# A change to a kernel

A Trainium2 kernel in raw Bass for eight cores. Each change is traced through the code before it is run; then its result is given, and at the end why.

## The inputs

From the reference program:

~~~python
kernel_name = 'mk_seq_postln_d1_jaxref_1024_22cbdc'
def setup_inputs(seed: int = 0):
    np.random.seed(seed)
    _w = jnp.asarray
    def _L0_attn_setup():
        import jax, jax.numpy as jnp
        import numpy as np
        DIM = 1024
        NUM_HEADS = 16
        NUM_GROUPS = 8
        def grouped_linear(x, w, b):
            B, N, Cin = x.shape
            G = w.shape[0]
            xg = x.reshape(B, N, G, Cin // G)
            out = jnp.einsum('bngi,gio->bngo', xg, w)
            out = out.reshape(B, N, -1)
            if b is not None:
                out = out + b
            return out
        key = jax.random.key(seed)
        k1, k2, k3, k4 = jax.random.split(key, 4)
        G = NUM_GROUPS
        x = jax.random.normal(k1, (2, 2048, DIM), dtype=jnp.float32)
        w_qkv = jax.random.normal(k2, (G, DIM // G, 3 * DIM // G), dtype=jnp.float32) * (DIM // G) ** (-0.5)
        w_proj = jax.random.normal(k3, (G, DIM // G, DIM // G), dtype=jnp.float32) * (DIM // G) ** (-0.5)
        b_proj = jax.random.normal(k4, (DIM,), dtype=jnp.float32) * 0.02
        return {'x': x, 'w_qkv': w_qkv, 'w_proj': w_proj, 'b_proj': b_proj}
    _L0_attn_in = _L0_attn_setup()
    def _L0_ffn_setup():
        import jax, jax.numpy as jnp
        import numpy as np
        HIDDEN = 1024
        INNER = 4096
        def _weight_quant(w):
            scale = 1.0 / jnp.clip(jnp.mean(jnp.abs(w)), 1e-05)
            wq = jnp.clip(jnp.round(w * scale), -1.0, 1.0) / scale
            return w + jax.lax.stop_gradient(wq - w)
        def _act_quant(x):
            scale = 127.0 / jnp.clip(jnp.max(jnp.abs(x), axis=-1, keepdims=True), 1e-05)
            xq = jnp.clip(jnp.round(x * scale), -128.0, 127.0) / scale
            return x + jax.lax.stop_gradient(xq - x)
        def _bitlinear(x, w):
            return jnp.einsum('bsi,oi->bso', _act_quant(x), _weight_quant(w))
        key = jax.random.key(seed)
        k0, k1, k2, k3 = jax.random.split(key, 4)
        x = jax.random.normal(k0, (4, 2048, HIDDEN), dtype=jnp.float32)
        w_gate = jax.random.normal(k1, (INNER, HIDDEN), dtype=jnp.float32) / np.sqrt(HIDDEN)
        w_up = jax.random.normal(k2, (INNER, HIDDEN), dtype=jnp.float32) / np.sqrt(HIDDEN)
        w_down = jax.random.normal(k3, (HIDDEN, INNER), dtype=jnp.float32) / np.sqrt(INNER)
        return {'x': x, 'w_gate': w_gate, 'w_up': w_up, 'w_down': w_down}
    _L0_ffn_in = _L0_ffn_setup()
    _d = {
        "L0_attn_x": _L0_attn_in["x"],
        "L0_attn_w_qkv": _L0_attn_in["w_qkv"],
        "L0_attn_w_proj": _L0_attn_in["w_proj"],
        "L0_attn_b_proj": _L0_attn_in["b_proj"],
        "L0_ffn_w_gate": _L0_ffn_in["w_gate"],
        "L0_ffn_w_up": _L0_ffn_in["w_up"],
        "L0_ffn_w_down": _L0_ffn_in["w_down"],
    }
    _x0 = _d["L0_attn_x"]
    _d["L0_attn_x"] = jax.random.normal(jax.random.fold_in(jax.random.key(seed), 1), (8, 2048, 1024), dtype=_x0.dtype)
    del _x0
    return _d
~~~

## The kernel

This version passes the check below. Parts that the changes do not touch are left out, as marked.

~~~python
import contextlib
from collections import deque
import numpy as np
import concourse.bass as bass
import concourse.mybir as mybir
from concourse.bass_utils import run_bass_kernel_spmd
F32 = mybir.dt.float32
BF16 = mybir.dt.bfloat16
FP16 = mybir.dt.float16
FP8 = mybir.dt.float8e4
I32 = mybir.dt.int32
I8 = mybir.dt.int8
# ... lines 13 to 17 left out
RND = 1536.0
BASE = 16512
LIMIT = 229344
NSTEP = 512
FIRST_SUM = 14
HALF = NSTEP // 2
PIECES = ((2, 0), (0, 0), (5, 0), (2, 1), (5, 1), (2, 2), (5, 2), (2, 3), (5, 3), (0, 1), (0, 2), (0, 3))
# ... lines 25 to 30 stand in the diff
    return P, qc, kc
class Schedule:
    def __init__(self):
        self.units = []
        self.place = {}
        self.counts = {}
        self.bank_user = {}
        self.slot_user = {}
        self.unit = 0
        self.now = 0
        self.step = 0
        self.later = []
# ... lines 43 to 45 left out
        self.bg = deque()
        self.bg_credit = 0.0
        self.pend = deque()
        self.d_done = 0
        self.pair_i = 0
        self.pairs = [(6, 7)]
        self.loaded = 0
        self.done_loads = set()
        self.slot_load = {}
        self.hold = True
# ... lines 56 to 61 stand in the diff
        self.slots_at_t0 = None
        self.slots_at_d0 = None
        self.make()
    def put(self, *unit):
        self.units.append(unit)
    def count(self, what, key, by=1):
        n = self.counts.get(what, 0)
        self.place[(what, key)] = n
        self.counts[what] = n + by
    def n(self, what, key):
        return self.place[(what, key)] + 1
    def take_bank(self, b, key):
        before = self.bank_user.get(b)
        self.bank_user[b] = key
        return 0 if before is None else self.n("evac", before)
    def weight_order(self):
        order = []
        xgroups = {0: 3, 8: 6, 16: 1, 26: 4, 36: 7}
        sums = [("sum", 1, k) for k in range(32)] + [("sum", 0, k) for k in range(22, 32)]
        ns = 0
        for n, (_, w, k) in enumerate(sums):
# ... lines 83 to 177 left out
        w, k, b, what = self.second.popleft()
# ... lines 179 to 183 left out
    def total(self, w, b):
        key = ("wtot", w)
        free = self.take_bank(b, key)
# ... lines 187 to 199 left out
        while (w, k) not in self.tern:
# ... lines 201 to 207 left out
    def run_later(self, force=False):
        again = True
        while again:
            again = False
            for n, (when, what, x) in enumerate(self.later):
                if force or when <= self.now:
                    self.later.pop(n)
                    if what == "mult":
                        self.count("mult", x)
                        self.put("mult", x)
                    elif self.gu_on:
                        self.totals.append(x)
                    else:
                        self.unit += 1
                        self.total(x, 6 + (self.unit - 1) % 2)
                    again = True
                    break
    def qkv(self, p, what, j):
        key = (p, what, j)
        b = 6 + self.unit % 2
        self.unit += 1
        free = self.take_bank(b, key)
# ... lines 230 to 241 left out
    def att_steps(self):
        i = self.step
        if i >= NSTEP:
            return
        for k in range(2):
            if i + 2 + k < NSTEP:
                self.put("st", i + 2 + k)
        if i >= HALF:
            self.count("pv", i)
            self.place[("pv", i + 1)] = self.place[("pv", i)]
            self.put("pv2", i)
            if i % 16 == 14:
                self.norm(i // 16)
        for k in range(2):
            self.now += 1
            if i < HALF:
                self.count("pv", i + k)
                self.put("pv1", i + k)
                if (i + k) % 16 == 15:
                    self.norm(i // 16)
            self.step += 1
            self.run_later()
            P, qc, kc = step_of(i + k)
            if qc == 0 and kc == 4 and 8 <= P + 1 < 16:
                self.put("pair", P + 1)
# ... lines 267 to 274 left out
    def bgstep(self, us):
        left = us + self.bg_credit
        while self.bg and left > 0:
            cost, *unit = self.bg.popleft()
            left -= cost
            kind, t = unit[0], unit[1]
            if kind == "ln0" or kind == "ln1":
                self.count("lnA", (kind, t), 1 if kind == "ln0" else LN_STATS + 1)
            elif kind == "x0":
                self.count("lnA", (kind, t))
            elif kind == "x1":
                self.count("lnA", (kind, t), 6)
            elif kind == "x2":
                self.count("lnA", (kind, t), 2)
            elif kind == "yn0" or kind == "yn1":
                self.count("lnB", (kind, t), 1 if kind == "yn0" else LN_STATS + 1)
            elif kind == "yn2":
                self.count("lnB", (kind, t))
            elif kind == "hmax":
# ... lines 294 to 303 stand in the diff
    def turn(self):
        while self.pend and self.pend[0][0] < self.d_done + 2:
            t, c = self.pend.popleft()
            self.put("hT", t, c)
            self.hT.add((t, c))
    def proj(self, t, hf):
        key = ("proj", t, hf)
        free = self.take_bank(6 + hf, key)
        self.count("proj", (t, hf))
# ... lines 313 to 316 left out
    def gu(self, t, oc, tick):
# ... lines 318 to 321 left out
        for w, b in ((0, gb), (1, ub)):
            key = ("gu", t, oc, w)
            free = self.take_bank(b, key)
            self.put("gu0", t, oc, w, b, free)
            tick(0.62)
            self.count("gu", (t, oc, w))
            self.count("evac", key)
            self.put("gu1", t, oc, w, b)
            if w == 1:
                self.bg.append((0.7, "hmax", t, oc))
# ... lines 332 to 339 stand in the diff
        self.put("sd", t)
        self.count("sd", t)
        for hf in range(2):
            key = ("down", t, hf)
            free = self.take_bank(pr[hf], key)
            for g in range(8):
                if g == 7:
                    self.count("down", (t, hf))
                    self.count("evac", key)
                self.put("down", t, hf, g, pr[hf], free)
                tick(1.1)
# ... lines 351 to 356 stand in the diff
        self.last_limit = [None] * 4
        self.last_abs = 32
        self.wgen = self.weight_units()
        for n, (g, j) in enumerate(PIECES):
            if n < 2:
                self.count("xcast_v", (g, j))
# ... lines 363 to 378 left out
        for i in range(0, 268, 2):
            P = i // 32
# ... lines 381 to 411 left out
        assert not todo
        while self.bg:
            self.bgstep(1.0)
# ... lines 415 to 428 stand in the diff
            acc[0] += rate
# ... lines 430 to 435 stand in the diff
            if not self.wdone:
                self.credit = min(self.credit + 0.8, 2.0)
                if self.credit > 0:
# ... lines 439 to 455 stand in the diff
                if t + 1 < 16:
                    self.put("xb", t + 1)
                    if t + 2 < 16 and (t + 2) // 8 == t // 8:
                        self.put("at", t + 2)
            elif kind == "GU":
                for oc in range(8):
                    self.need_weights(1, 8 * (oc // 2) + 7)
# ... lines 463 to 468 stand in the diff
                        self.need_weights(2, k)
                    self.slots_at_d0 = dict(self.slot_user)
                self.put("xp", t)
            else:
                while (t, 3) not in self.hT:
                    self.bgstep(1.0)
                self.down(t, tick)
        while self.bg:
# ... lines 477 to 480 left out
    def lacks(self, sem, n):
        if n <= self.value.get(sem.name, 0):
            return False
        self.value[sem.name] = n
        return True
class Signals:
    def __init__(self, ctx, nc):
        def one(name):
            return ctx.enter_context(nc.semaphore(name))
        def some(name, n):
# ... lines 491 to 503 stand in the diff
        self.kl, self.vl, self.ql = some("kl", 2), some("vl", 2), some("ql", 2)
        self.at = some("at", 2)
        self.xb, self.atl, self.xps, self.xqT = some("xb", 2), some("atl", 2), some("xps", 2), some("xqT", 2)
        self.hqT = [some(f"hqT{b}_", 4) for b in range(2)]
        self.y2l, self.yst = some("y2l", 2), some("yst", 2)
def build():
    nc = bass.Bass("TRN2", target_bir_lowering=False)
    ctx = contextlib.ExitStack()
    xT_d = nc.dram_tensor("xT", [8, 128, 2048], F32, kind="ExternalInput")
# ... lines 513 to 516 left out
    w_d = [nc.dram_tensor(n, [32, 128, 1024], F32, kind="ExternalInput")
# ... lines 518 to 524 left out
    off = [BASE]
    def alloc(name, shape, dtype, at=None):
        nbytes = mybir.dt.size(dtype)
        for d in shape[1:]:
            nbytes *= d
        nbytes = (nbytes + 31) // 32 * 32
        if at is None:
            at = off[0]
            off[0] = at + nbytes
        assert at + nbytes <= LIMIT, f"SBUF overflow: {name} {at + nbytes}"
        return nc.alloc_sbuf_tensor_at(name, list(shape), dtype, offset=at), at
    W_sb, W_o = [], []
    for n in ("wgq", "wuq", "wdq"):
        t_, wo = alloc(n, [128, 32, 1024], FP8)
# ... lines 539 to 547 stand in the diff
    AT = [alloc(f"AT{i}", [128, 7, 128], BF16)[0] for i in range(2)]
    blo, _ = alloc("blo", [128, 1024], BF16, at=off[0] - 3584)
    b3, _ = alloc("b3", [128, 1024], BF16)
    onesb, _ = alloc("onesb", [128, 128], BF16)
    wproj_sb, _ = alloc("wproj_sb", [128, 1024], BF16)
    XB = [alloc(f"XB{i}", [128, 1024], F32)[0] for i in range(2)]
    XQ, XQo = alloc("XQ", [128, 1024], BF16)
    XQh, _ = alloc("XQh", [128, 1024], FP16, at=XQo)
    G1 = [alloc(f"G1{i}", [128, 1024], I8)[0] for i in range(4)]
    xqT = []
    for i in range(2):
        t_, o_ = alloc(f"xqT{i}", [128, 8, 128], BF16)
        xqT.append(t_)
        if i == 0:
            QS, _ = alloc("QS", [128, 2, 1024], BF16, at=o_)
# ... lines 563 to 568 left out
    bmid, _ = alloc("bmid", [128, 1024], BF16, at=XQo)
    h_sb, hh_sb, h_o = [], [], []
# ... lines 571 to 575 left out
    wqkv_sb, _ = alloc("wqkv_sb", [128, 3072], BF16, at=h_o[0])
    hqT, hqT_o = [], []
    for i in range(2):
        t_, o_ = alloc(f"hqT{i}", [128, 32, 128], BF16)
        hqT.append(t_)
        hqT_o.append(o_)
    Y2, Y2_o = [], []
    for i in range(2):
# ... lines 584 to 589 stand in the diff
    RC = alloc("RC", [128, 16], F32)[0]
    RS = alloc("RS", [128, 16], F32)[0]
    ones, _ = alloc("ones", [128, 128], F32)
    asum, _ = alloc("asum", [128, 96], F32)
    wst, _ = alloc("wst", [128, 24], F32)
    lnA, _ = alloc("lnA", [128, 32], F32)
    lnB, _ = alloc("lnB", [128, 32], F32)
    tsc, _ = alloc("tsc", [128, 16], F32)
    csc, _ = alloc("csc", [128, 16], F32)
    sdc, _ = alloc("sdc", [128, 16], F32)
    hm, _ = alloc("hm", [128, 32], F32)
# ... lines 601 to 608 left out
    def bank(i, n=1):
        return ps[:, 512 * i: 512 * (i + n)]
    S = Signals(ctx, nc)
# ... lines 612 to 617 left out
    def of_tile(t):
        return 16 * (t // 2 + 1)
    def stored(p):
        return 16 * (p // 2 + 1)
    def rows_stored(P):
        return 16 * (P + 1 - P // 8)
# ... lines 624 to 627 left out
    with nc.Block() as block:
        @block.sync
        def _(e):
# ... lines 631 to 635 left out
            def slot_free(user):
                if user is None:
                    return
                what, key = user
# ... lines 640 to 654 left out
                if what == "wmul_a" and w.lacks(S.wmul_a, v):
                    e.wait_ge(S.wmul_a, v)
                if what == "qkv" and w.lacks(S.qkv, v):
                    e.wait_ge(S.qkv, v)
            for kind, *a in units:
                if kind == "wload":
# ... lines 661 to 663 left out
                    src = xT_d[wi][:, 1024 * k:1024 * k + 1024] if o[0] == "x" else w_d[wi][k]
                    e.dma_start(stage[s][:, :], src).then_inc(S.stg[s], 16)
                elif kind == "xb":
                    t, = a
                    if t >= 2:
                        e.wait_ge(S.lnA, n("lnA", ("x2", t - 2)))
                        e.wait_ge(S.xps[t % 2], of_tile(t - 2))
# ... lines 671 to 681 left out
                        e.wait_ge(S.qst[0], stored(6))
                        e.wait_ge(S.qst[1], stored(7))
                    e.dma_start_transpose(xqT[t % 2][:, :, :], XQ[:, :]).then_inc(S.xqT[t % 2], 16)
                elif kind == "hT":
# ... lines 686 to 692 stand in the diff
                        for s in ((6, 7), (2, 3))[b]:
                            slot_free(plan.slots_at_t0[s])
                    e.dma_start_transpose(hqT[b][:, 8 * c:8 * c + 8, :],
                                          h_sb[b][:, 1024 * c:1024 * c + 1024]).then_inc(S.hqT[b][c], 16)
                elif kind == "xp":
                    t, = a
                    b = t % 2
                    e.wait_ge(S.xps[b], of_tile(t))
                    if t < 2:
                        slot_free(plan.slots_at_d0[t])
                    else:
                        e.wait_ge(S.yst[b], of_tile(t - 2))
                    e.dma_start(Y2[b][:, :], xp_s[128 * t:128 * t + 128, :]).then_inc(S.y2l[b], 16)
                elif kind == "yn2":
                    t, = a
                    e.wait_ge(S.lnB, n("lnB", ("yn2", t)))
                    e.dma_start(y_d[128 * t:128 * t + 128, :], Y2[t % 2][:, :]).then_inc(S.yst[t % 2], 16)
            for b in range(2):
                e.wait_ge(S.yst[b], of_tile(14))
        @block.scalar
        def _(e):
# ... lines 714 to 716 left out
            for i, co in enumerate((1024, 0, 2048)):
                e.copy(wqkv_sb[:, co:co + 256], stage[6][:, 256 * i:256 * i + 256])._wait_ge(
                    S.w0[i], 16).then_inc(S.wcopy, 1)
            blocks = 0
            for kind, *a in units:
                if kind == "st":
                    i, = a
                    e.activation(P_sb[i % 4][:, :], bank(2 * (i % 2), 2), AF.Exp, bias=-C0,
                                 scale=0.125)._wait_ge(S.st, i + 1).then_inc(S.exp, 1)
                elif kind == "wsum" and a[0][1] == 2:
                    o, = a
                    _, _, k, s, _ = o
                    if w.lacks(S.tern, n("tern", (1, 31))):
                        e.wait_ge(S.tern, n("tern", (1, 31)))
# ... lines 731 to 735 left out
                elif kind == "wmul" and a[0][1] == 2:
                    o, b, _, limited, _ = a
                    _, wi, k, s, loaded = o
                    if limited is not None and w.lacks(S.tern, n("tern", limited)):
                        e.wait_ge(S.tern, n("tern", limited))
                    if w.lacks(S.wstat, 5):
                        e.wait_ge(S.wstat, 5)
                    i = e.activation(G1[b][:, :], stage[s][:, :], AF.Identity, bias=0.0, scale=wst[:, 18:19])
# ... lines 744 to 749 stand in the diff
                    blocks += 1
                    if w.lacks(S.lnA, n("lnA", ("x1", t)) + 3):
                        e.wait_ge(S.lnA, n("lnA", ("x1", t)) + 3)
                    if blocks > 2:
                        before = divmod(8 * t + oc - 2, 8)
                        e.wait_ge(S.evac, n("evac", ("gu", *before, 1)))
                    e.activation(T_sb[j][:, :], bank(b), AF.Tanh, bias=0.0, scale=tsc[:, t:t + 1])._wait_ge(
                        S.gu, n("gu", (t, oc, 0))).then_inc(S.tanh, 1)
        @block.vector
        def _(e):
# ... lines 760 to 764 left out
            def rsqrt(ln, var, out, s, v):
                x, y, a = ln[:, var:var + 1], ln[:, out:out + 1], ln[:, out + 1:out + 2]
                xi, yi, ai = x.bitcast(I32), y.bitcast(I32), a.bitcast(I32)
                e.tensor_scalar(x, x, EPS, None, ALU.add)._wait_ge(s, v).then_inc(s, 1)
                e.tensor_scalar(ai, xi, 1, None, ALU.arith_shift_right)._wait_ge(s, v + 1).then_inc(s, 1)
                e.tensor_scalar(yi, ai, -1, 0x5F3759DF, ALU.mult, ALU.add)._wait_ge(s, v + 2).then_inc(s, 1)
                for r in range(3):
                    u = v + 3 + 3 * r
                    e.tensor_scalar(a, y, y, x, ALU.mult, ALU.mult)._wait_ge(s, u).then_inc(s, 1)
                    e.tensor_scalar(a, a, -0.5, 1.5, ALU.mult, ALU.add)._wait_ge(s, u + 1).then_inc(s, 1)
                    e.tensor_scalar(y, y, a, None, ALU.mult)._wait_ge(s, u + 2).then_inc(s, 1)
            blocks = 0
            for kind, *a in units:
                if kind == "qkv":
                    p, what, j, b, _ = a
                    buf = p % 2
                    if what == "v":
                        if p >= 2:
                            if w.lacks(S.pv, n("pv", 32 * (p - 2) + 31)):
                                e.wait_ge(S.pv, n("pv", 32 * (p - 2) + 31))
# ... lines 785 to 802 left out
                    e.tensor_copy(dst, bank(b))._wait_ge(S.qkv, n("qkv", (p, what, j))).then_inc(S.evac, 1)
                elif kind == "bias":
                    e.memset(b3[:, :], 0.0).then_inc(S.bias, 1)
                    e.wait_ge(S.bias0, 16)
                    e.tensor_copy(b3[0:1, :], bf[0:1, :])._wait_ge(S.bias, 1).then_inc(S.bias, 1)
                    e.tensor_tensor(bf[0:1, :], bf[0:1, :], b3[0:1, :], ALU.subtract)._wait_ge(
                        S.bias, 2).then_inc(S.bias, 1)
                    e.tensor_copy(bmid[0:1, :], bf[0:1, :])._wait_ge(S.bias, 3).then_inc(S.bias, 1)
# ... lines 811 to 905 left out
                elif kind == "proj":
                    t, hf, _ = a
                    b = t % 2
                    sl = slice(512 * hf, 512 * hf + 512)
# ... lines 910 to 946 left out
                elif kind == "x2":
                    t, = a
                    v = n("lnA", ("x2", t))
                    if t >= 1:
                        e.wait_ge(S.xqT[(t - 1) % 2], of_tile(t - 1))
                    e.tensor_scalar(XQh[:, :], XB[t % 2][:, :], lnA[:, 19:20], RND, ALU.mult, ALU.add)._wait_ge(
                        S.lnA, n("lnA", ("x1", t)) + 5).then_inc(S.lnA, 1)
                    e.tensor_scalar(XQ[:, :], XQh[:, :], -RND, None, ALU.add)._wait_ge(S.lnA, v).then_inc(S.lnA, 1)
                elif kind == "gu1":
                    t, oc, wi, b = a
                    T = T_sb[blocks % 2]
                    if wi == 0:
                        e.scalar_tensor_tensor(T[:, :], T[:, :], 1.0, bank(b), ALU.add, ALU.mult)._wait_ge(
                            S.tanh, blocks + 1).then_inc(S.evac, 1)
# ... lines 961 to 963 left out
                    if oc == 0 and t >= 2:
                        for c in range(4):
                            e.wait_ge(S.hqT[hb][c], of_tile(t - 2))
                    if oc == 0 and t == 0:
                        e.wait_ge(S.qkv, qkv_all)
                    if oc == 0 and t == 1:
                        for s in (4, 5):
                            what, key = plan.slots_at_t0[s]
                            if what == "wmul_p":
                                e.wait_ge(S.wmul_p, n("wmul_p", key))
                            else:
                                e.wait_ge(S.wmul_v, n("wmul_v", key))
                    if w.lacks(S.evac, n("evac", ("gu", t, oc, 0))):
                        e.wait_ge(S.evac, n("evac", ("gu", t, oc, 0)))
                    e.scalar_tensor_tensor(h_sb[hb][:, 512 * oc:512 * oc + 512], bank(b), csc[:, t:t + 1], T[:, :],
                                           ALU.mult, ALU.mult)._wait_ge(
                        S.gu, n("gu", (t, oc, 1))).then_inc(S.evac, 1)
                elif kind == "hmax":
                    t, oc = a
                    c = 8 * (t % 2) + oc
                    e.tensor_reduce(hm[:, c:c + 1], h_sb[t % 2][:, 512 * oc:512 * oc + 512], AX.X, ALU.max,
                                    apply_absolute_value=True)._wait_ge(
                        S.evac, n("evac", ("gu", t, oc, 1))).then_inc(S.hmax, 1)
                elif kind == "hscale":
# ... lines 988 to 990 left out
                    e.tensor_reduce(hm[:, 16:17], hm[:, c:c + 8], AX.X, ALU.max)._wait_ge(
                        S.hmax, n("hmax", (t, 7))).then_inc(S.hs, 1)
                    e.tensor_scalar(sdc[:, t:t + 1], hm[:, 16:17], 1e-5, None, ALU.max)._wait_ge(
                        S.hs, v).then_inc(S.hs, 1)
                    e.reciprocal(hm[:, 18:19], sdc[:, t:t + 1])._wait_ge(S.hs, v + 1).then_inc(S.hs, 1)
                    e.tensor_scalar(hm[:, 19:20], hm[:, 18:19], 127.0, None, ALU.mult)._wait_ge(
                        S.hs, v + 2).then_inc(S.hs, 1)
                elif kind == "hquant":
                    t, c = a
                    b = t % 2
                    v = n("hq", (t, c))
                    sl = slice(1024 * c, 1024 * c + 1024)
                    i = e.tensor_scalar(hh_sb[b][:, sl], h_sb[b][:, sl], hm[:, 19:20], RND, ALU.mult, ALU.add)
                    if w.lacks(S.hs, n("hs", t) + 3):
                        i._wait_ge(S.hs, n("hs", t) + 3)
# ... lines 1006 to 1011 stand in the diff
                        e.wait_ge(S.wstat, 6)
                    e.tensor_scalar(sdc[:, t:t + 1], sdc[:, t:t + 1], wst[:, 20:21], None, ALU.mult).then_inc(S.sd, 1)
                elif kind == "down" and a[2] == 7:
                    t, hf, _, b, _ = a
                    Y = Y2[t % 2]
                    sl = slice(512 * hf, 512 * hf + 512)
                    if hf == 0:
                        e.wait_ge(S.sd, n("sd", t))
                        e.wait_ge(S.y2l[t % 2], of_tile(t))
                    e.scalar_tensor_tensor(Y[:, sl], bank(b), sdc[:, t:t + 1], Y[:, sl], ALU.mult, ALU.add)._wait_ge(
                        S.down, n("down", (t, hf))).then_inc(S.evac, 1)
                elif kind == "yn0":
                    t, = a
                    e.bn_stats(lnB[:, 0:6], Y2[t % 2][:, 0:512])._wait_ge(
                        S.evac, n("evac", ("down", t, 0))).then_inc(S.lnB, 1)
                elif kind == "yn1":
                    t, = a
                    v = n("lnB", ("yn1", t))
                    e.bn_stats(lnB[:, 6:12], Y2[t % 2][:, 512:1024])._wait_ge(
                        S.evac, n("evac", ("down", t, 1))).then_inc(S.lnB, 1)
                    e.bn_aggr(lnB[:, 12:14], lnB[:, 0:12])._wait_ge(S.lnB, v).then_inc(S.lnB, 1)
                    rsqrt(lnB, 13, 14, S.lnB, v + 1)
                elif kind == "yn2":
                    t, = a
                    Y = Y2[t % 2]
                    e.tensor_scalar(Y[:, :], Y[:, :], lnB[:, 12:13], lnB[:, 14:15], ALU.subtract, ALU.mult)._wait_ge(
                        S.lnB, n("lnB", ("yn1", t)) + LN_STATS).then_inc(S.lnB, 1)
        @block.tensor
        def _(e):
# ... lines 1041 to 1049 left out
            def bank_free(v):
                if w.lacks(S.evac, v):
                    e.wait_ge(S.evac, v)
            for kind, *a in units:
                if kind == "qkv":
                    p, what, j, b, free = a
# ... lines 1056 to 1073 left out
                elif kind == "st":
# ... lines 1075 to 1092 left out
                    for h in range(2):
                        lo = 64 * h
# ... lines 1095 to 1126 left out
                elif kind == "pv2":
# ... lines 1128 to 1151 left out
                    m.then_inc(S.pv, 1)
                elif kind == "wtot":
                    wi, b, free = a
# ... lines 1155 to 1160 left out
                elif kind == "proj":
                    t, hf, free = a
                    b, bk = t % 2, 6 + hf
# ... lines 1164 to 1167 left out
                    if w.lacks(S.atl[b], of_tile(t)):
                        e.wait_ge(S.atl[b], of_tile(t))
# ... lines 1170 to 1175 left out
                    for j in range(4):
                        g = 4 * hf + j
                        src = AT[b][:, g, :] if g < 7 else AO7[:, 128 * (t % 8):128 * (t % 8) + 128]
# ... lines 1179 to 1181 left out
                elif kind == "gu0" or kind == "gu1":
                    t, oc, wi, b = a[:4]
                    half = int(kind == "gu1")
                    q, ol = divmod(oc, 2)
                    if half == 0:
                        if w.lacks(S.xqT[t % 2], of_tile(t)):
                            e.wait_ge(S.xqT[t % 2], of_tile(t))
                        bank_free(a[4])
                    for ic in range(4 * half, 4 * half + 4):
                        if w.lacks(S.tern, n("tern", (wi, 8 * q + ic))):
                            e.wait_ge(S.tern, n("tern", (wi, 8 * q + ic)))
                        m = e.matmul(bank(b), xqT[t % 2][:, ic, :],
                                     W_sb[wi][:, 8 * q + ic, 512 * ol:512 * ol + 512],
# ... lines 1195 to 1204 stand in the diff
                        if w.lacks(S.tern, n("tern", (2, jc))):
                            e.wait_ge(S.tern, n("tern", (2, jc)))
                        m = e.matmul(bank(b), hqT[t % 2][:, jc, :], W_sb[2][:, jc, 512 * hf:512 * hf + 512],
                                     start=(jc == 0), stop=(jc == 31))
                    if g == 7:
                        m.then_inc(S.down, 1)
        @block.gpsimd
        def _(e):
# ... lines 1213 to 1220 left out
            for i, (lo, hi) in enumerate(((256, 1024), (1280, 2048), (2304, 3072))):
                e.dma_start(wqkv_sb[:, lo:hi], wqkv_d[:, lo:hi]).then_inc(S.w1[i], 16)
            e.dma_start(wproj_sb[:, :], wproj_d[:, :]).then_inc(S.wproj, 16)
            for kind, *a in units:
                if kind == "bias":
                    e.wait_ge(S.bias, 6)
                    e.dma_start(b3[1:2, :], bmid[0:1, :]).then_inc(S.bias1, 16)
                    e.dma_start(b3[2:3, :], blo[0:1, :]).then_inc(S.bias1, 16)
                elif kind == "qkv" and a[2] == 3:
                    p, what = a[:2]
                    buf = p % 2
                    e.wait_ge(S.evac, n("evac", (p, what, 3)))
                    if what == "k":
                        e.dma_start(k_s[p], K_sb[buf][:, :]).then_inc(S.kst[buf], 16)
                    elif what == "v":
                        e.dma_start(v_s[p], V_sb[buf][:, :, :].rearrange("p k c -> p (k c)")).then_inc(S.vst[buf], 16)
                    else:
                        e.dma_start(q_s[p], QS[:, buf, :]).then_inc(S.qst[buf], 16)
                elif kind == "pair":
                    P, = a
# ... lines 1241 to 1244 left out
                    e.dma_start(K_sb[buf][:, :], k_s[p]).then_inc(S.kl[buf], 16)
                    if w.lacks(S.qst[buf], stored(p)):
                        e.wait_ge(S.qst[buf], stored(p))
                    e.dma_start(Q_sb[buf][:, :], q_s[p]).then_inc(S.ql[buf], 16)
                    e.wait_ge(S.pv, n("pv", 32 * (P - 2) + 31))
                    if w.lacks(S.vst[buf], stored(P - 2 if P < 10 else p)):
                        e.wait_ge(S.vst[buf], stored(P - 2 if P < 10 else p))
                    e.dma_start(V_sb[buf][:, :, :].rearrange("p k c -> p (k c)"), v_s[p]).then_inc(S.vl[buf], 16)
# ... lines 1253 to 1257 left out
                elif kind == "wmul" and not a[2] and a[0][1] < 2:
                    o, b, _, limited, _ = a
                    _, wi, k, s, loaded = o
                    if limited is not None and w.lacks(S.tern, n("tern", limited)):
                        e.wait_ge(S.tern, n("tern", limited))
                    if w.lacks(S.wstat, 2):
                        e.wait_ge(S.wstat, 2)
                    i = e.tensor_scalar(G1[b][:, :], stage[s][:, :], wst[:, 8 * wi + 2:8 * wi + 3], 1.0,
                                        ALU.mult, ALU.mult)
# ... lines 1267 to 1272 stand in the diff
                    p, qg, b = P % 8, 2 * (P // 8) + qc, u % 2
                    v = n("norm", u) + (NORM_A if u < 16 else NORM_B) - 1
                    if p == 7:
# ... lines 1276 to 1281 left out
                    if before >= 0:
                        e.wait_ge(S.at[qc], rows_stored(before))
# ... lines 1284 to 1286 left out
                    e.dma_start(at_s[4 * qg:4 * qg + 4, :, p, :].rearrange("t r q -> r t q"),
                                AO[b][:, :].rearrange("r (t q) -> r t q", t=4)).then_inc(S.at[qc], 16)
                elif kind == "at":
# ... lines 1290 to 1294 left out
                    if w.lacks(S.at[qg % 2], rows_stored(6 + 8 * (qg // 2))):
                        e.wait_ge(S.at[qg % 2], rows_stored(6 + 8 * (qg // 2)))
# ... lines 1297 to 1320 left out
~~~

## The check

Each version is built for the chip and then run in the instruction-level simulator with its race detector on. The run must end, and the outputs must be finite and agree with the reference within bounds. A version can fail by a data race, a semaphore race, a deadlock, NaN or inf, wrong values, a read of memory that it has not written, or a refusal by the build. The simulator fills memory that was never written with NaN and refuses most reads of bytes that still belong to an earlier tile.

## Change 1, to the kernel above

~~~diff
--- before.py
+++ after.py
@@ -25,6 +25,22 @@
 LN_STATS = 13
 LN_QUANT = 9
 NORM_A, NORM_B = 4, 9
+PRODUCTS = {
+    "P1": (("y", 0, 0),),
+    "P5": (("y", 1, 1), ("y", 0, 1)),
+    "P6": (("r", "P1"), ("ry", 0, 1)),
+    "P3": (("y", 0, 1),),
+    "P7": (("r", None), ("ry", 1, 1), ("ry", 1, 0)),
+    "P2": (("y", 0, 0),),
+    "P4": (("y", 1, 0),),
+}
+RELEASE = {"P1": ("P6", 0), "P5": ("P5", 1), "P6": ("P6", 0), "P3": ("P3", 0), "P7": ("P7", 0), "P2": ("P2", 0),
+           "P4": ("P4", 0)}
+COMBINED = {"P5": 1, "P6": 2, "P7": 3, "P4": 4}
+SUMMED = {"P7": 0, "P5": 1, "P6": 2, "P3": 3}
+LAST = {(0, 0): ("P2", 0), (0, 1): ("P3", 0), (1, 0): ("P4", 0), (1, 1): ("P7", 1)}
+BEHIND = {("P6", 1): ("P6", 0), ("P3", 0): ("P6", 1), ("P7", 0): ("P6", 1), ("P7", 1): ("P7", 0),
+          ("P2", 0): ("P1", 0), ("P4", 0): ("P7", 2)}
 def step_of(i):
     P, r = divmod(i, 32)
     qc, kc = divmod(r, 16)
@@ -56,6 +72,7 @@
         self.stat = set()
         self.tern = set()
         self.hT = set()
+        self.sums = set()
         self.second = deque()
         self.g1_n = 0
         self.wdone = False
@@ -294,10 +311,17 @@
                 self.count("hmax", (t, unit[2]))
             elif kind == "hscale":
                 self.count("hs", t, 4)
+            elif kind == "hq0":
+                self.count("hqa", (t, unit[2]))
+            elif kind == "hq1":
+                self.count("hq", (t, unit[2]))
             elif kind == "hquant":
                 self.count("hq", (t, unit[2]), 2)
+            elif kind == "ds":
+                self.count("ds", (t, unit[2]))
+                self.sums.add((t, unit[2]))
             self.put(*unit)
-            if kind == "hquant":
+            if kind == "hquant" or kind == "hq1":
                 self.pend.append((t, unit[2]))
                 self.turn()
         self.bg_credit = min(0.0, left)
@@ -332,8 +356,12 @@
             tick(0.62)
         if oc == 7:
             self.bg.append((1.0, "hscale", t))
-            for c in range(4):
-                self.bg.append((0.75, "hquant", t, c))
+            if t < 8:
+                for c in range(4):
+                    self.bg.append((0.75, "hquant", t, c))
+            else:
+                self.bg.extend(((0.1, "hq0", t, 0), (0.1, "hq0", t, 1), (0.65, "hq1", t, 0), (0.1, "hq0", t, 2),
+                                (0.65, "hq1", t, 1), (0.1, "hq0", t, 3), (0.65, "hq1", t, 2), (0.65, "hq1", t, 3)))
     def down(self, t, tick):
         pr = self.pairs[self.pair_i % len(self.pairs)]
         self.pair_i += 1
@@ -351,6 +379,32 @@
         self.d_done = t + 1
         self.turn()
         self.bg.extend(((0.62, "yn0", t), (2.6, "yn1", t), (0.8, "yn2", t)))
+    def down_pair(self, t, tick):
+        banks = [b for k in range(4) for b in self.pairs[(self.pair_i + k) % 4]]
+        self.pair_i += 4
+        for k in range(2):
+            self.put("sd", t + k)
+            self.count("sd", t + k)
+        for bk, p in zip(banks, PRODUCTS):
+            key = ("dd", t, *RELEASE[p])
+            free = self.take_bank(bk, key)
+            for g in range(4):
+                if g == 3:
+                    self.count("dd", (t, p))
+                    for i in range(len(PRODUCTS[p])):
+                        self.count("evac", ("dd", t, p, i))
+                self.put("dd", t, p, g, bk, free, banks[0])
+                tick(1.1)
+            if p == "P2" or p == "P4":
+                k = int(p == "P4")
+                for hf in range(2):
+                    self.place[("evac", ("down", t + k, hf))] = self.place[("evac", ("dd", t, *LAST[(k, hf)]))]
+                self.bg.extend(((0.62, "yn0", t + k), (2.6, "yn1", t + k), (0.8, "yn2", t + k)))
+        self.d_done = t + 2
+        self.turn()
+    def combine(self, i):
+        self.count("tm", i)
+        self.put("tm", i)
     def make(self):
         self.order = self.weight_order()
         self.loads = [o for o in self.order if len(o) == 5 and o[4]]
@@ -415,14 +469,14 @@
         self.gu_on = True
         seq = [("P", 1), ("GU", 0), ("P", 2), ("GU", 1), ("P", 3), ("GU", 2), ("P", 4), ("GU", 3)]
         seq += [("X", 0), ("D", 0), ("X", 1), ("D", 1)]
-        for t in range(4, 7):
+        for t in range(4, 6):
             seq += [("P", t + 1), ("GU", t), ("X", t - 2), ("D", t - 2)]
-        seq += [("GU", 7), ("X", 5), ("D", 5), ("X", 6), ("D", 6), ("P", 8), ("X", 7), ("D", 7)]
+        seq += [("P", 7), ("GU", 6), ("GU", 7), ("E", 0), ("X", 4), ("D", 4), ("P", 8), ("X", 5), ("D", 5)]
         seq += [("P", 9), ("GU", 8)]
-        for t in range(9, 15):
-            seq += [("P", t + 1), ("GU", t), ("X", t - 1), ("D", t - 1)]
-        seq += [("GU", 15), ("X", 14), ("D", 14), ("X", 15), ("D", 15)]
-        n_q = 7 * 2 + 8 * 32 + 6 * 16
+        for t in (6, 8, 10):
+            seq += [("P", t + 4), ("GU", t + 3), ("X", t), ("X", t + 1), ("DD", t), ("P", t + 5), ("GU", t + 4)]
+        seq += [("X", 12), ("X", 13), ("DD", 12), ("GU", 15), ("X", 14), ("D", 14), ("X", 15), ("D", 15)]
+        n_q = 7 * 2 + 8 * 32 + 4 * 16
         rate = (NSTEP - self.step) / (n_q - 4.0)
         acc = [0.0]
         def tick(us):
@@ -430,6 +484,8 @@
             if acc[0] >= 2.0 and self.step < NSTEP:
                 acc[0] -= 2.0
                 self.att_steps()
+            if self.step >= 484 and "tm" not in self.counts:
+                self.combine(0)
             if self.step >= NSTEP:
                 self.now += 1
                 self.run_later()
@@ -439,17 +495,18 @@
                     self.weight_step()
             self.bgstep(us)
         for kind, t in seq:
-            if kind == "P":
+            if kind == "E":
+                while self.step < NSTEP:
+                    self.att_steps()
+                while self.later:
+                    self.run_later(force=True)
+                while self.bg:
+                    self.bgstep(1.0)
+                self.put("at", 8)
+                self.put("at", 9)
+            elif kind == "P":
                 if t == 8:
-                    while self.step < NSTEP:
-                        self.att_steps()
-                    while self.later:
-                        self.run_later(force=True)
-                    while self.bg:
-                        self.bgstep(1.0)
                     self.pairs = [(6, 7), (0, 1), (2, 3), (4, 5)]
-                    self.put("at", 8)
-                    self.put("at", 9)
                 for hf in range(2):
                     self.proj(t, hf)
                     tick(0.3)
@@ -463,6 +520,17 @@
                     if t == 0 and oc == 7:
                         self.slots_at_t0 = dict(self.slot_user)
                     self.gu(t, oc, tick)
+                    if t == 8 and oc < 3:
+                        self.combine(oc + 1)
+                    if t in (9, 11, 13, 14) and oc == 3:
+                        for i in range(4):
+                            self.bg.append((1.2, "ds", t - 3 if t < 14 else 12, i))
+            elif kind == "DD":
+                while (t, 3) not in self.sums:
+                    self.bgstep(1.0)
+                self.down_pair(t, tick)
+                if t == 12:
+                    self.combine(4)
             elif kind == "X":
                 if t == 0:
                     for k in range(32):
@@ -491,13 +559,15 @@
             return [one(f"{name}{i}") for i in range(n)]
         self.qkv, self.st, self.pv, self.acc = one("qkv"), one("st"), one("pv"), one("acc")
         self.wtot, self.proj, self.gu, self.down = one("wtot"), one("proj"), one("gu"), one("down")
+        self.dd = one("dd")
         self.wcopy, self.exp, self.tanh, self.wabs = one("wcopy"), one("exp"), one("tanh"), one("wabs")
-        self.wmul_a = one("wmul_a")
+        self.wmul_a, self.hqa = one("wmul_a"), one("hqa")
         self.xcast_v, self.bias, self.wsum, self.wred = one("xcast_v"), one("bias"), one("wsum"), one("wred")
         self.wstat, self.wmul_v, self.tern, self.evac = one("wstat"), one("wmul_v"), one("tern"), one("evac")
         self.norm, self.lnA, self.lnB, self.hmax = one("norm"), one("lnA"), one("lnB"), one("hmax")
-        self.hs, self.hq, self.sd = one("hs"), one("hq"), one("sd")
+        self.hs, self.hq, self.sd, self.ds = one("hs"), one("hq"), one("sd"), one("ds")
         self.ones, self.xcast, self.wmul_p, self.mult = one("ones"), one("xcast"), one("wmul_p"), one("mult")
+        self.tm = one("tm")
         self.w0, self.x0, self.w1, self.stg = some("w0_", 3), some("x0_", 12), some("w1_", 3), some("stg", 30)
         self.bias0, self.bias1, self.wproj = one("bias0"), one("bias1"), one("wproj")
         self.kst, self.vst, self.qst = some("kst", 2), some("vst", 2), some("qst", 2)
@@ -539,9 +609,16 @@
         W_sb.append(t_)
         W_o.append(wo)
     xT_sb, _ = alloc("xT_sb", [128, 8, 2048], BF16, at=wo)
-    K_sb = [alloc(f"K{i}", [128, 2048], BF16)[0] for i in range(2)]
-    V_sb = [alloc(f"V{i}", [128, 16, 128], BF16)[0] for i in range(2)]
-    Q_sb = [alloc(f"Q{i}", [128, 1024], BF16)[0] for i in range(2)]
+    T1, T1_o = alloc("T1", [128, 16, 512], FP8, at=off[0])
+    T2, _ = alloc("T2", [128, 16, 512], FP8, at=T1_o + 8192)
+    T4, _ = alloc("T4", [128, 16, 512], FP8, at=T1_o + 16384)
+    S2, _ = alloc("S2", [128, 16, 128], FP16, at=T1_o + 24576)
+    R, _ = alloc("R", [128, 512], F32, at=T1_o + 28672)
+    K_sb, V_sb, Q_sb = [], [], []
+    for i in range(2):
+        K_sb.append(alloc(f"K{i}", [128, 2048], BF16)[0])
+        V_sb.append(alloc(f"V{i}", [128, 16, 128], BF16)[0])
+        Q_sb.append(alloc(f"Q{i}", [128, 1024], BF16)[0])
     P_sb = [alloc(f"P{i}", [128, 1024], BF16)[0] for i in range(4)]
     AO = [alloc(f"AO{i}", [128, 512], BF16)[0] for i in range(2)]
     AO7 = alloc("AO7", [128, 1024], BF16)[0]
@@ -584,6 +661,8 @@
         t_, o_ = alloc(f"Y2{i}", [128, 1024], F32)
         Y2.append(t_)
         Y2_o.append(o_)
+    S3, S3_o = alloc("S3", [128, 16, 128], BF16, at=off[0])
+    S4, _ = alloc("S4", [128, 16, 128], FP16, at=S3_o + 4096)
     U_sb = [alloc(f"U{i}", [128, 512], F32)[0] for i in range(2)]
     RB = alloc("RB", [128, 512], F32)[0]
     DT = alloc("DT", [128, 512], F32)[0]
@@ -686,7 +765,11 @@
                     t, c = a
                     b = t % 2
                     e.wait_ge(S.hq, n("hq", (t, c)) + 1)
-                    if t >= 2:
+                    if t >= 8:
+                        v = n("dd", (t - 2 - b, "P4"))
+                        if w.lacks(S.dd, v):
+                            e.wait_ge(S.dd, v)
+                    elif t >= 2:
                         if w.lacks(S.down, n("down", (t - 2, 1))):
                             e.wait_ge(S.down, n("down", (t - 2, 1)))
                     else:
@@ -744,6 +827,14 @@
                     if loaded:
                         i._wait_ge(S.stg[s], loads(o))
                     i.then_inc(S.wmul_a, 1)
+                elif kind == "hq0":
+                    t, c = a
+                    b = t % 2
+                    sl = slice(1024 * c, 1024 * c + 1024)
+                    i = e.activation(hh_sb[b][:, sl], h_sb[b][:, sl], AF.Identity, bias=RND, scale=hm[:, 19:20])
+                    if w.lacks(S.hs, n("hs", t) + 3):
+                        i._wait_ge(S.hs, n("hs", t) + 3)
+                    i.then_inc(S.hqa, 1)
                 elif kind == "gu1" and a[2] == 0:
                     t, oc, _, b = a
                     j = blocks % 2
@@ -1006,6 +1097,59 @@
                     i.then_inc(S.hq, 1)
                     e.tensor_scalar(h_sb[b][:, sl], hh_sb[b][:, sl], -RND, None, ALU.add)._wait_ge(
                         S.hq, v).then_inc(S.hq, 1)
+                elif kind == "hq1":
+                    t, c = a
+                    sl = slice(1024 * c, 1024 * c + 1024)
+                    e.tensor_scalar(h_sb[t % 2][:, sl], hh_sb[t % 2][:, sl], -RND, None, ALU.add)._wait_ge(
+                        S.hqa, n("hqa", (t, c))).then_inc(S.hq, 1)
+                elif kind == "ds":
+                    t, i = a
+                    lo, hi = slice(0, 16), slice(16, 32)
+                    if i == 0:
+                        if w.lacks(S.mult, n("mult", 31)):
+                            e.wait_ge(S.mult, n("mult", 31))
+                        for b in range(2):
+                            if w.lacks(S.at[b], rows_stored(14)):
+                                e.wait_ge(S.at[b], rows_stored(14))
+                        for b in range(2):
+                            for c in range(2):
+                                e.wait_ge(S.hqT[b][c], of_tile(t))
+                        e.tensor_tensor(S3[:, :, :], hqT[0][:, lo, :], hqT[1][:, lo, :], ALU.subtract).then_inc(S.ds, 1)
+                    elif i == 1:
+                        for c in range(2, 4):
+                            e.wait_ge(S.hqT[1][c], of_tile(t))
+                        e.tensor_tensor(hqT[1][:, lo, :], hqT[1][:, lo, :], hqT[1][:, hi, :], ALU.add)._wait_ge(
+                            S.ds, n("ds", (t, 0))).then_inc(S.ds, 1)
+                    elif i == 2:
+                        e.tensor_tensor(S2[:, :, :], hqT[1][:, lo, :], hqT[0][:, lo, :], ALU.subtract)._wait_ge(
+                            S.ds, n("ds", (t, 1))).then_inc(S.ds, 1)
+                    else:
+                        for c in range(2, 4):
+                            e.wait_ge(S.hqT[0][c], of_tile(t))
+                        e.tensor_tensor(S4[:, :, :], hqT[0][:, hi, :], S2[:, :, :], ALU.subtract)._wait_ge(
+                            S.ds, n("ds", (t, 2))).then_inc(S.ds, 1)
+                elif kind == "dd" and a[2] == 3:
+                    t, p, _, b, _, b1 = a
+                    for i, (what, *x) in enumerate(PRODUCTS[p]):
+                        if (p, i) in BEHIND:
+                            e.wait_ge(S.evac, n("evac", ("dd", t, *BEHIND[(p, i)])))
+                        if what != "r":
+                            k, hf = x
+                            Y, sl = Y2[k], slice(512 * hf, 512 * hf + 512)
+                            if w.lacks(S.sd, n("sd", t + k)):
+                                e.wait_ge(S.sd, n("sd", t + k))
+                            if w.lacks(S.y2l[k], of_tile(t)):
+                                e.wait_ge(S.y2l[k], of_tile(t))
+                            src = bank(b) if what == "y" else R[:, :]
+                            step = e.scalar_tensor_tensor(Y[:, sl], src, sdc[:, t + k:t + k + 1], Y[:, sl],
+                                                          ALU.mult, ALU.add)
+                        elif x[0] is not None:
+                            step = e.tensor_tensor(R[:, :], bank(b), bank(b1), ALU.add)
+                        else:
+                            step = e.tensor_tensor(R[:, :], bank(b), R[:, :], ALU.add)
+                        if i == 0:
+                            step._wait_ge(S.dd, n("dd", (t, p)))
+                        step.then_inc(S.evac, 1)
                 elif kind == "sd":
                     t, = a
                     if w.lacks(S.wstat, 6):
@@ -1195,10 +1339,44 @@
                                      start=(ic == 0), stop=(ic == 7))
                     if half == 1:
                         m.then_inc(S.gu, 1)
+                elif kind == "dd":
+                    t, p, g, b, free, _ = a
+                    if g == 0:
+                        bank_free(free)
+                        if p in COMBINED and w.lacks(S.tm, COMBINED[p]):
+                            e.wait_ge(S.tm, COMBINED[p])
+                    Wd = W_sb[2]
+                    for jc in range(4 * g, 4 * g + 4):
+                        hi = 16 + jc
+                        need = None
+                        if p == "P1":
+                            lhs, rhs, need = hqT[0][:, jc, :], Wd[:, jc, 0:512], (0, jc // 8)
+                        elif p == "P2":
+                            lhs, rhs, need = hqT[0][:, hi, :], Wd[:, hi, 0:512], (0, hi // 8)
+                        elif p == "P3":
+                            lhs, rhs = S4[:, jc, :], Wd[:, hi, 512:1024]
+                        elif p == "P4":
+                            lhs, rhs, need = hqT[1][:, hi, :], T4[:, jc, :], (1, hi // 8)
+                        elif p == "P5":
+                            lhs, rhs = hqT[1][:, jc, :], T1[:, jc, :]
+                        elif p == "P6":
+                            lhs, rhs = S2[:, jc, :], T2[:, jc, :]
+                        else:
+                            lhs, rhs = S3[:, jc, :], Wd[:, jc, 512:1024]
+                        if need is not None:
+                            if w.lacks(S.hqT[need[0]][need[1]], of_tile(t)):
+                                e.wait_ge(S.hqT[need[0]][need[1]], of_tile(t))
+                        elif w.lacks(S.ds, n("ds", (t, SUMMED[p]))):
+                            e.wait_ge(S.ds, n("ds", (t, SUMMED[p])))
+                        m = e.matmul(bank(b), lhs, rhs, start=(jc == 0), stop=(jc == 15))
+                    if g == 3:
+                        m.then_inc(S.dd, 1)
                 elif kind == "down":
                     t, hf, g, b, free = a
                     if g == 0:
                         bank_free(free)
+                        if t >= 14 and w.lacks(S.tm, n("tm", 4)):
+                            e.wait_ge(S.tm, n("tm", 4))
                     for jc in range(4 * g, 4 * g + 4):
                         if w.lacks(S.hqT[t % 2][jc // 8], of_tile(t)):
                             e.wait_ge(S.hqT[t % 2][jc // 8], of_tile(t))
@@ -1267,6 +1445,27 @@
                     if loaded:
                         i._wait_ge(S.stg[s], loads(o))
                     i.then_inc(S.wmul_p, 1)
+                elif kind == "tm":
+                    i, = a
+                    Wd = W_sb[2]
+                    b11, b12 = Wd[:, 0:16, 0:512], Wd[:, 0:16, 512:1024]
+                    b21, b22 = Wd[:, 16:32, 0:512], Wd[:, 16:32, 512:1024]
+                    if i == 0:
+                        e.wait_ge(S.pv, n("pv", 32 * 14 + 31))
+                        e.wait_ge(S.tern, max(n("tern", (2, k)) for k in range(32)))
+                        e.tensor_tensor(T1[:, :, :], b12, b11, ALU.subtract, saturate=False).then_inc(S.tm, 1)
+                    elif i == 1:
+                        e.wait_ge(S.pv, n("pv", NSTEP - 1))
+                        e.tensor_tensor(T2[:, :, :], b22, T1[:, :, :], ALU.subtract, saturate=False)._wait_ge(S.tm, 1).then_inc(S.tm, 1)
+                    elif i == 2:
+                        e.wait_ge(S.tm, 1)
+                        e.tensor_tensor(b12, b22, b12, ALU.subtract, saturate=False)._wait_ge(
+                            S.down, n("down", (5, 1))).then_inc(S.tm, 1)
+                    elif i == 3:
+                        e.tensor_tensor(T4[:, :, :], b21, T2[:, :, :], ALU.subtract, saturate=False)._wait_ge(S.tm, 2).then_inc(S.tm, 1)
+                    else:
+                        e.tensor_tensor(b12, b22, b12, ALU.subtract, saturate=False)._wait_ge(
+                            S.dd, n("dd", (12, "P7"))).then_inc(S.tm, 1)
                 elif kind == "mult":
                     u, = a
                     P, qc = divmod(u, 2)
~~~

### Trace

1. The diff in order.
   - Constants: seven products `P1`..`P7`, plus release, combine and ordering tables.
   - `bgstep`: `hq0` counts `hqa`, `hq1` counts `hq` by 1, `ds` counts `ds`; `hq1` now feeds `pend`.
   - `gu`: tiles 8 and up replace four `hquant` units with four `hq0` and four `hq1`.
   - `down_pair` and `combine` are new, with `dd` and `tm` units.
   - The sequence in `make`: pairs 6, 8, 10 and 12 by `DD`; an `E` entry drains attention.
   - Semaphores `dd`, `hqa`, `ds`, `tm` are added.
   - Aliases: T1, T2, T4, S2, R over K/V/Q/P/AO; S3, S4 over U_sb/RB/DT.
   - Sync: `hT` for t >= 8 waits on `dd`.
   - Scalar: `hq0`. Vector: `hq1`, `ds`, `dd`. Tensor: `dd`, and a `tm` gate on `down` for t >= 14. GpSimd: `tm`.

2. Algebra. With A11, A12 = `hqT[0]` low and high, and A21, A22 = `hqT[1]` low and high, the `ds` steps give S3 = A11-A21, S1 = A21+A22 (in place), S2 = S1-A11, S4 = A12-S2. The `tm` steps give T1 = B12-B11, T2 = B22-T1, T3 = B22-B12 (in place of B12), T4 = B21-T2.
   - C11 = P1+P2, C12 = P5+(P1+P6)+P3, C22 = P5+(P1+P6+P7), C21 = (P1+P6+P7)+P4. `PRODUCTS` adds exactly these; the reversed sign of T4 matches the plus on P4.
   - Integers: S1 and S3 reach 254 (exact in BF16), S2 381 and S4 508 (exact in FP16); if the weights are ternary, T reaches 4, exact in FP8. The values hold.

3. Aliases in bytes from T1's start. K0 0..4096, V0 ..8192, Q0 ..10240, K1 ..14336, V1 ..18432, Q1 ..20480, P0..P3 ..28672, AO ..30720, AO7 after that. T1 takes K0 and V0, T2 8192..16384, T4 16384..24576, S2 24576..28672, R 28672..30720, which stops at AO7.
   - Does T1 land on live keys? `tm` 0 waits for pv 479, the end of pair 14, the last on buffer 0. T2 waits for pv 511. T4 follows on the same queue, past that wait.
   - R over AO: `ds` 0 waits `rows_stored(14)` = 16*(15-1) = 224 on both `S.at`, fourteen stores each, covering pairs 0..6 and 8..14. S3 and S4 follow the wait on mult 31.

4. Are weights changed under a reader? `tm` 2 rewrites B12 and waits for `down` (5,1); D0..D5 all stand before it. `tm` 4 waits for `dd` (12, P7), then B12 = B22-T3, and `down` for t >= 14 waits `n("tm", 4)` = 5. This closes.

5. Are S2, S3, S4 and hqT rewritten while products read them? Transposes of tiles 8 and 9 wait for `dd` (6, "P4") through `t - 2 - b`, the last product of the pair on the tensor queue; `ds` for pair 8 waits for those transposes. The Trainium skill's tensor engine page says matmuls start and complete in program order, so P4's increment covers the earlier products.

6. The new quantisation. On Scalar, `hq0` waits `hs` n+3, reads `hm[:, 19:20]`, writes `hh_sb` and increments `hqa`. On Vector, `hq1` waits `n("hqa", (t, c))` and increments `S.hq` once. Can the next `hscale` overwrite column 19 under Scalar? `hq1` (t,3) stands before it on Vector and waits for the last `hqa`. That closes.

7. Who consumes `S.hq`? The sync line, left as context in the diff, is `e.wait_ge(S.hq, n("hq", (t, c)) + 1)`.
   - For `hquant`, `self.count("hq", ..., 2)` reserves two. First trip, (0,0): place 0, n = 1, wait 2; the two Vector instructions bring 2. This is right.
   - Tiles 0..7: 8 tiles * 4 chunks * 2 = 64 increments; chunk (7,3) has place 62, n 63, wait 64. This is right.
   - For `hq1`, the default `by=1` reserves one, with one `.then_inc(S.hq, 1)`. Chunk (8,0): place 64, n 65, wait 66, although its own increment brings only 65. The wait asks for (8,1) as well.

8. Does some other increment supply the extra? `hq0` raises `hqa` only, and no other printed line raises `S.hq`.
   - Middle trip, (9,3): place 64+7 = 71, n 72, wait 73, which is `hq1` (10,0). GU 10 needs transposes of tile 8 and its own xqT. The tile 8 transposes stand earlier on sync, and P 10 precedes GU 9, so xqT(10) is planned to go earlier as well. This probably passes late.
   - Last trip, (15,3): tiles 8..15 add 8*4 = 32 increments, so the total is 96. Place 95, n 96, wait 97. Nothing ever makes the 97th increment.

9. Following that wait: the transpose `hT` (15,3) is never issued, so `S.hqT[1][3]` never reaches `of_tile(15)` = 128. Tensor's `down` for t = 15 waits for that value at jc = 24 and stops. `S.down` for (15,0) never comes, Vector stops in its evacuation, and sync never reaches the final `yst` waits. No timing avoids it, because the count is fixed by the plan.

10. Remaining places. X entries stand after earlier `yn2` work by a whole GU (about 20 us of ticks), so `xp` should not block ahead of its `yst`. `bias=RND` on Scalar is a constant other than 0.0, as `-C0` is in the Exp line; the Trainium skill allows an immediate bias. FP16 against FP8 operands: the Trainium skill does not say they are refused.

11. Weighing. The algebra, aliases and product ordering hold in the printed lines. The transpose wait keeps the `+ 1` of a two-increment unit while `hq1` makes only one, so the last chunk asks for 97 of 96. That is certain on every schedule; a build refusal over an operand is only possible. The forecast is a hang on the sync queue.

Verdict before the run: it deadlocks (chance of passing: 4 in 100).

### Result

The version was refused by the build.

~~~text
AssertionError: tensor_tensor: in0 and in1 cannot both be in PSUM; an instruction reads at most one non-scalar input from PSUM (copy one to SBUF first)
  line 1514, in kernel: nc = build()
  line 849, in build: @block.vector
  line 1147, in _: step = e.tensor_tensor(R[:, :], bank(b), bank(b1), ALU.add)
~~~

## Trying a fix

The message says that one Vector `tensor_tensor` takes both inputs from PSUM. The step is P6's `("r", "P1")`, which adds `bank(b)` (P6) to `bank(b1)` (P1). The PSUM page of the Trainium skill allows one PSUM input, and step 2 of the trace checked only the algebra. P1 can pass through SBUF. Copying it into R when P1 is evacuated needs no new buffer: P6 then adds its bank to R, as P7 does. The copy gets a count of its own in `PRODUCTS`, P6 waits for it through `BEHIND`, and P1's bank is released by it. No other printed Vector step reads two banks. Steps 7 to 9 found a second fault, hidden by the refusal: `hq1` makes one increment, so the wait for (15,3) asks for 97 of 96. The extra 1 belongs only to tiles below 8.

~~~diff
--- before.py
+++ after.py
@@ -27,7 +27,7 @@
 NORM_A, NORM_B = 4, 9
 PRODUCTS = {
-    "P1": (("y", 0, 0),),
+    "P1": (("y", 0, 0), ("r", "P1")),
     "P5": (("y", 1, 1), ("y", 0, 1)),
-    "P6": (("r", "P1"), ("ry", 0, 1)),
+    "P6": (("r", None), ("ry", 0, 1)),
     "P3": (("y", 0, 1),),
     "P7": (("r", None), ("ry", 1, 1), ("ry", 1, 0)),
@@ -35,10 +35,10 @@
     "P4": (("y", 1, 0),),
 }
-RELEASE = {"P1": ("P6", 0), "P5": ("P5", 1), "P6": ("P6", 0), "P3": ("P3", 0), "P7": ("P7", 0), "P2": ("P2", 0),
+RELEASE = {"P1": ("P1", 1), "P5": ("P5", 1), "P6": ("P6", 0), "P3": ("P3", 0), "P7": ("P7", 0), "P2": ("P2", 0),
            "P4": ("P4", 0)}
 COMBINED = {"P5": 1, "P6": 2, "P7": 3, "P4": 4}
 SUMMED = {"P7": 0, "P5": 1, "P6": 2, "P3": 3}
 LAST = {(0, 0): ("P2", 0), (0, 1): ("P3", 0), (1, 0): ("P4", 0), (1, 1): ("P7", 1)}
-BEHIND = {("P6", 1): ("P6", 0), ("P3", 0): ("P6", 1), ("P7", 0): ("P6", 1), ("P7", 1): ("P7", 0),
+BEHIND = {("P6", 0): ("P1", 1), ("P6", 1): ("P6", 0), ("P3", 0): ("P6", 1), ("P7", 0): ("P6", 1), ("P7", 1): ("P7", 0),
           ("P2", 0): ("P1", 0), ("P4", 0): ("P7", 2)}
 def step_of(i):
@@ -765,5 +765,5 @@
                     t, c = a
                     b = t % 2
-                    e.wait_ge(S.hq, n("hq", (t, c)) + 1)
+                    e.wait_ge(S.hq, n("hq", (t, c)) + int(t < 8))
                     if t >= 8:
                         v = n("dd", (t - 2 - b, "P4"))
@@ -1145,5 +1145,5 @@
                                                           ALU.mult, ALU.add)
                         elif x[0] is not None:
-                            step = e.tensor_tensor(R[:, :], bank(b), bank(b1), ALU.add)
+                            step = e.tensor_copy(R[:, :], bank(b))
                         else:
                             step = e.tensor_tensor(R[:, :], bank(b), R[:, :], ALU.add)
~~~

Every sum now reads one bank, and the wait for (15,3) asks for 96. The new R write in P1 follows P1's `y2l[0]` wait, which the previous pair's stored rows place after P7's last read of R; for pair 6 the waits of `ds` 0 cover AO. `evac` gains one count a pair, reserved and made from the same table. The tensor and gpsimd blocks were not built yet, so a refusal of `saturate` or of FP16 against FP8 may still show. A pass is more likely than not. Chance of passing: 66 in 100.

The patched version passed the check.

The run confirms that the build takes the kernel and that the simulated run ends with agreeing outputs; the patched version was not run on a chip. The patch cures both faults, but neither hunk was tested alone. The seven products and their operands stay. What it gives up is one added Vector copy per pair. The fields `banks[0]` in the unit and `b1` in the Vector branch now serve nothing and can go.

## Why change 1 failed

The rule is a limit of the engine, stated in the assertion and on the PSUM page of the Trainium skill. Before the change, each printed Vector step that drained a matmul took its other tensor, where it had one, from SBUF: `Y[:, sl]` in `down`, `T[:, :]` in `gu1`. For the second fault the rule is that a wait may ask for no more increments than the plan makes; `hquant`, with two per chunk, had justified the constant.

The trace in hindsight. The failing place is in no step. Step 2 took `P1+P6` from `PRODUCTS` without asking where both addends lie. Of operands, step 10 looked only at `bias=RND` and at the matmul's FP16 with FP8 operands. Step 11 therefore called a build refusal "only possible" when it was certain and came first; the forecast of a hang, and the verdict, named a failure that this version never reaches.

The counts in steps 7 to 9 are right, but that fault was not run, because no program was built. Step 8's guess that the middle trip passes late looked only at what GU 10 needs. `DD` 6 puts `hT` (9,3) on sync before P 11 puts `xb` for tile 12, and the plan puts `proj` (12,0) before `hq1` (10,0) on Vector. If `proj` waits for that load, which is in lines left out, the hang would already come there; the cured wait removes this case too. In the patched version the last wait asks for 96, the number that the plan makes, and the run ends.

To carry over. When a change makes a Vector instruction combine two matmul results, check the memory of each tensor input: at most one may be in PSUM. Do this for every new operand before following semaphores, since the build meets it first.
